# A change to a kernel

A Trainium2 kernel in raw Bass. Each change is traced through the code before it is run; then its result is given, and at the end why.

## The inputs

The reference program's inputs, by name, type and shape:

~~~text
L0_attn_x: float32 [4, 512, 128]
L0_attn_w_qkv: float32 [128, 384]
L0_attn_w_proj: float32 [128, 128]
L0_ffn_Wg: float32 [8, 128, 128]
L0_ffn_Wu: float32 [8, 128, 128]
L0_ffn_Wd: float32 [8, 128, 128]
L0_ffn_Wr: float32 [128, 8]
L0_ffn_temperature: float32 [1]
L1_attn_Wq: float32 [128, 128]
L1_attn_bq: float32 [128]
L1_attn_Wk: float32 [128, 128]
L1_attn_bk: float32 [128]
L1_attn_Wv: float32 [128, 128]
L1_attn_bv: float32 [128]
L1_attn_Wo: float32 [128, 128]
L1_attn_bo: float32 [128]
L1_ffn_router_w: float32 [32, 128]
L1_ffn_router_bias: float32 [32]
L1_ffn_gate_w: float32 [32, 128, 128]
L1_ffn_up_w: float32 [32, 128, 128]
L1_ffn_down_w: float32 [32, 128, 128]
L1_ffn_sgate_w: float32 [512, 128]
L1_ffn_sup_w: float32 [512, 128]
L1_ffn_sdown_w: float32 [128, 512]
~~~

## The kernel

This version passes the check below. Parts that the changes do not touch are left out, as marked.

~~~python
import math
from contextlib import ExitStack
import numpy as np
import concourse.bass as bass
from concourse import mybir
F32 = mybir.dt.float32
F32R = mybir.dt.float32r
U32 = mybir.dt.uint32
I32 = mybir.dt.int32
ALU = mybir.AluOpType
ACT = mybir.ActivationFunctionType
AX = mybir.AxisListType.X
P = 128
class Signal:
    def __init__(self, sem, step=1):
        self.sem, self.step, self.base = sem, step, 0
        self.inc = sem, step
    def __call__(self, n):
        return self.sem, self.base + n * self.step
    def ends(self, n):
        self.base += n * self.step
def build(nc, a, out):
    B, S, D = a["x"].shape
    T = B * S
    NT = T // P
    TB = S // P
    GW = 4 * P
    NG = T // GW
    PE, DVE, SCL, POOL, SP = nc.tensor, nc.vector, nc.scalar, nc.gpsimd, nc.sync
    with ExitStack() as ctx:
        def sb(name, shape, dt=F32, scope=ctx):
            return scope.enter_context(nc.sbuf_tensor(name, shape, dt))
        def signal(name, step=1):
            return Signal(ctx.enter_context(nc.semaphore(name)), step)
        banks = ctx.enter_context(nc.psum_tensor("banks", [P, 8, 512], F32))
        bank = [banks[:, n, :] for n in range(8)]
        x = sb("x", [P, NT, D])
        ROW = D + 12
        rows_x = sb("rows_x", [P, NT, ROW])
        xn = rows_x[:, :, 0:D]
        xnT = sb("xnT", [P, T])
        ident = sb("ident", [P, P])
        ident2 = sb("ident2", [P, 64])
        headmask = sb("headmask", [P, 16])
        blockones = sb("blockones", [P, P])
        iota_e = sb("iota_e", [P, 32])
        mhalf = sb("mhalf", [P, NT])
        ones, before = sb("ones", [P, P]), sb("before", [P, P])
        upto = sb("upto", [32, 64])
        steps64, full64 = sb("steps64", [32, 32]), sb("full64", [32, 32])
        own2, own64, row64, spare = sb("own2", [P, 2]), sb("own64", [P, 2]), sb("row64", [P, 1]), sb("spare", [P, P])
        zeros = sb("zeros", [P, ROW])
# ... lines 53 to 58 stand in the diff
        pool_const, dve_const = signal("pool_const"), signal("dve_const")
        n_small = [0]
        CENTER, LOWER, UPPER = 1.0 / math.e, 0.5 - math.log(4.0 / 3.0), 0.5
        xr = a["x"].rearrange("b (t p) d -> p (b t) d", p=P)
        def load_x(g):
            SP.dma_start(x[:, 4 * g:4 * g + 4, :], xr[:, 4 * g:4 * g + 4, :]).then_inc(*x_loaded[g].inc)
        load_x(0)
        load_x(1)
        def load_small(name, shape, src):
            t = sb(name, shape)
            SCL.dma_start(t[:], src).then_inc(*small_loaded.inc)
            n_small[0] += 1
            return t
        Wr0, temp = sb("Wr0", [D, 8]), sb("temp", [P, 1])
        SCL.dma_start(Wr0[:, :], a["Wr"]).then_inc(*route_loaded.inc)
        SCL.dma_start(temp[:, :], a["temp"].rearrange("(o a) -> o a", o=1).broadcast_to([P, 1])).then_inc(*route_loaded.inc)
        wqkv = load_small("wqkv", [D, 3 * D], a["wqkv"])
        wproj = load_small("wproj", [D, D], a["wproj"])
        Wr1 = load_small("Wr1", [D, 32], a["WrT"])
        rbias = load_small("rbias", [P, 32], a["rbias"].rearrange("(o a) -> o a", o=1).broadcast_to([P, 32]))
        wq1, wk1, wv1, wo1 = (load_small(n, [D, D], a[n]) for n in ("Wq", "Wk", "Wv", "Wo"))
        bq1, bk1, bv1 = (load_small(n, [D, 1], a[n].rearrange("(d o) -> d o", o=1)) for n in ("bq", "bk", "bv"))
        bo1 = load_small("bo", [P, D], a["bo"].rearrange("(o d) -> o d", o=1).broadcast_to([P, D]))
        smalls = small_loaded(n_small[0])
        def constants():
            POOL.memset(ident[:, :], 0.0).then_inc(*pool_const.inc)
            POOL.memset(ident2[:, :], 0.0).then_inc(*pool_const.inc)
            POOL.memset(headmask[:, :], 1.0).then_inc(*pool_const.inc)
            POOL.iota(iota_e[:, :], pattern=[[1, 32]], base=0, channel_multiplier=0,
                      allow_small_or_imprecise_dtypes=True).then_inc(*pool_const.inc)
            POOL.memset(ones[:, :], 1.0).then_inc(*pool_const.inc)
            POOL.memset(zeros[:, :], 0.0).then_inc(*pool_const.inc)
            POOL.iota(steps64[:, :], pattern=[[64, 32]], base=0, channel_multiplier=0,
                      allow_small_or_imprecise_dtypes=True).then_inc(*pool_const.inc)
            POOL.iota(full64[:, :], pattern=[[64, 32]], base=63, channel_multiplier=0,
                      allow_small_or_imprecise_dtypes=True).then_inc(*pool_const.inc)
            POOL.iota(own2[:, :], pattern=[[1, 2]], base=0, channel_multiplier=2,
                      allow_small_or_imprecise_dtypes=True).then_inc(*pool_const.inc)
            POOL.iota(spare[:, :], pattern=[[P, P]], base=4 * T, channel_multiplier=1,
                      allow_small_or_imprecise_dtypes=True).then_inc(*pool_const.inc)
            POOL.iota(rows_x[:, :, D + 4:D + 8], pattern=[[4 * P, NT], [1, 4]], base=0, channel_multiplier=4,
                      allow_small_or_imprecise_dtypes=True).then_inc(*pool_const.inc)
            POOL.wait_ge(*pool_const(11))
            POOL.affine_select(out=ident[:, :], in_=ident[:, :], compare_op=ALU.not_equal, fill=1.0,
                               base=0, pattern=[[-1, P]], channel_multiplier=1).then_inc(*pool_const.inc)
            for n, base in enumerate((0, -64)):
                POOL.affine_select(out=ident2[:, :], in_=ident2[:, :], compare_op=ALU.not_equal, fill=1.0,
                                   base=base, pattern=[[-1, 64]], channel_multiplier=1).then_inc(*pool_const.inc)
                POOL.wait_ge(*pool_const(13 + n))
            POOL.affine_select(out=headmask[:, :], in_=headmask[:, :], compare_op=ALU.is_ge, fill=0.0,
                               base=0, pattern=[[-8, 16]], channel_multiplier=1).then_inc(*pool_const.inc)
            POOL.wait_ge(*pool_const(15))
            POOL.affine_select(out=headmask[:, :], in_=headmask[:, :], compare_op=ALU.is_ge, fill=0.0,
                               base=7, pattern=[[8, 16]], channel_multiplier=-1).then_inc(*pool_const.inc)
            POOL.memset(mhalf[:, :], -0.5).then_inc(*pool_const.inc)
            POOL.affine_select(out=before[:, :], in_=ones[:, :], compare_op=ALU.is_ge, fill=0.0,
                               base=-1, pattern=[[1, P]], channel_multiplier=-1).then_inc(*pool_const.inc)
            POOL.wait_ge(*pool_const(18))
            for n in range(2):
                POOL.affine_select(out=upto[:, 32 * n:32 * n + 32], in_=ones[0:32, 0:32], compare_op=ALU.is_ge, fill=0.0,
                                   base=-n, pattern=[[1, 32]], channel_multiplier=-1).then_inc(*pool_const.inc)
                POOL.wait_ge(*pool_const(19 + n))
            DVE.memset(blockones[0:64, 0:64], 1.0).then_inc(*dve_const.inc)
            DVE.memset(blockones[0:64, 64:P], 0.0).then_inc(*dve_const.inc)
            DVE.memset(blockones[64:P, 0:64], 0.0).then_inc(*dve_const.inc)
            DVE.memset(blockones[64:P, 64:P], 1.0).then_inc(*dve_const.inc)
            DVE.memset(off_center[:, :], 0.5 - CENTER).then_inc(*dve_const.inc)
            DVE.wait_ge(*pool_const(9))
            DVE.tensor_scalar(row64[:, :], own2[:, 0:1], 0.5, None, ALU.mult).then_inc(*dve_const.inc)
            DVE.wait_ge(*dve_const(6))
            DVE.tensor_scalar(row64[64:P, :], row64[64:P, :], -64.0, None, ALU.add).then_inc(*dve_const.inc)
            DVE.tensor_scalar(own64[:, :], own2[:, :], 64.0, None, ALU.mult).then_inc(*dve_const.inc)
            for engine in (PE, SCL, DVE, POOL, SP):
                engine.wait_ge(*pool_const(20))
                engine.wait_ge(*dve_const(8))
        dve_chain, pool_chain = signal("dve_chain"), signal("pool_chain")
        links = {"dve": 0, "pool": 0}
        def DV(instruction):
            instruction.then_inc(*dve_chain.inc)
            links["dve"] += 1
            DVE.wait_ge(*dve_chain(links["dve"]))
        def PO(instruction):
            instruction.then_inc(*pool_chain.inc)
            links["pool"] += 1
            POOL.wait_ge(*pool_chain(links["pool"]))
        def keep_busy(n, b):
            for _ in range(n):
                PE.matmul(b[:, 0:3 * D], ident[:, :], wqkv[:, :], start=True, stop=True)
        def keep_warm(n, b):
            for _ in range(n):
                PE.matmul(b[:, 0:P], ident[:, :], ident[:, :], start=True, stop=True)
# ... lines 150 to 156 stand in the diff
                ts = range(4 * g, 4 * g + 4)
                DVE.wait_ge(*ready)
                for t in ts:
                    last = DVE.bn_stats(out=stats[:, t, :], in_=x[:, t, :])
                DV(last)
# ... lines 162 to 174 stand in the diff
                    last = DVE.tensor_scalar(xn[:, t, :], x[:, t, :], mv[:, t, 0:1], rstd[:, t:t + 1], ALU.subtract, ALU.mult)
                last.then_inc(*xn_ready.inc)
            def transposes(self, g, meanwhile=0, b=6):
                if self.turn[g]:
                    PE.wait_ge(*xT_ready(self.turn[g]))
                keep_busy(meanwhile, bank[6])
                PE.wait_ge(*xn_ready(self.turn[g] + 1))
                for t in range(4):
                    last = PE.transpose(bank[b][:, t * P:(t + 1) * P], xn[:, 4 * g + t, :], ident[:, :])
                last.then_inc(*xT_transposed.inc)
            def copy(self, g, b=6):
                SCL.wait_ge(*self.transposed(g))
                SCL.copy(xnT[:, g * GW:(g + 1) * GW], bank[b][:, :]).then_inc(*xT_ready.inc)
            def transposed(self, g):
# ... lines 189 to 195 stand in the diff
                self.w = sb(f"w{name}", [P, 3, P], F32, scope)
                self.high, self.low = (sb(f"w_{n}{name}", [P, 2, P], F32R, scope) for n in ("high", "low"))
        kept = [Expert(f"{n}") for n in range(4)]
        sg = [sb(f"sg{p}", [P, GW]) for p in range(2)]
        hT = [sb(f"hT{p}", [P, GW]) for p in range(2)]
        wtab = sb("wtab", [P, NT, 32])
        x_high_ready, x_low_ready = signal("x_high_ready"), signal("x_low_ready")
        expert_loaded = [signal(f"expert_loaded{n}", 16) for n in range(2)]
        w_high_ready, w_low_ready = signal("w_high_ready"), signal("w_low_ready")
        scaled_done, wtab_ready, sorted_low_ready = signal("scaled_done"), signal("wtab_ready"), signal("sorted_low_ready")
        gate_done, up_done, down_done = signal("gate_done"), signal("up_done"), signal("down_done")
        silu_done, hidden_done, added = signal("silu_done"), signal("hidden_done"), signal("added")
        logits_done = signal("logits_done")
        route_exp_in, route_exp_done = signal("route_exp_in"), signal("route_exp_done")
        r_home = sb("r_home", [P, 4, NT, 32])
        r = {n: r_home[:, i, :, :] for i, n in enumerate("abcd")}
        top = sb("top", [P, NT, 8])
        topi = sb("topi", [P, NT, 8], U32)
        topf = sb("topf", [P, NT, 8])
        red = {n: sb(f"red_{n}", [P, NT]) for n in ("a", "b", "c", "d")}
        class FFN0:
            E = 8
            PARTS = ((0, 1), (1, 2), (2, NG))
            @staticmethod
            def logits(g, norm):
                PE.wait_ge(*norm.ready(g))
                if g in (1, 2):
                    PE.wait_ge(*route_exp_in(g))
                for t in range(4 * g, 4 * g + 4):
                    last = PE.matmul(bank[7][:, 256 + t * 8:264 + t * 8], xnT[:, t * P:(t + 1) * P], Wr0[:, :], start=True, stop=True)
                last.then_inc(*logits_done.inc)
            @staticmethod
            def scalar_route(n):
                lo, hi = FFN0.PARTS[n]
                z, fb = (r[k][:, 4 * lo:4 * hi, 0:8] for k in "ad")
                SCL.wait_ge(*route_exp_in(n + 1))
                SCL.activation(z, z, ACT.Tanh, scale=0.5).then_inc(*route_exp_done.inc)
                SCL.wait_ge(*route_exp_done(3 * n + 1))
                SCL.activation(fb, z, ACT.Abs, scale=0.5, bias=off_center[:, 0:1]).then_inc(*route_exp_done.inc)
                SCL.wait_ge(*route_exp_done(3 * n + 2))
                SCL.activation(fb, fb, ACT.Tanh, scale=-1.0 / 0.6).then_inc(*route_exp_done.inc)
            @staticmethod
            def route(n):
                lo, hi = FFN0.PARTS[n]
                ids, N = slice(4 * lo, 4 * hi), 4 * (hi - lo)
                z, spot, w, fb = (r[k][:, ids, 0:8] for k in "abcd")
                total, none = (red[k][:, ids] for k in "ab")
                def all8(ap2):
                    return ap2.unsqueeze(2).broadcast_to([P, N, 8])
                DVE.wait_ge(*logits_done(hi))
                DVE.tensor_scalar(z, bank[7][:, 256 + 32 * lo:256 + 32 * hi].rearrange("p (t e) -> p t e", e=8), temp[:, 0:1], None,
                                  ALU.mult).then_inc(*route_exp_in.inc)
                yield "read"
                DVE.wait_ge(*route_exp_done(3 * n + 3))
                DV(DVE.tensor_scalar(w, fb, -1.0, 1.0, ALU.mult, ALU.add))
                DVE.reciprocal(w, w)
                DV(DVE.tensor_scalar(spot, z, 2.0 * LOWER - 1.0, None, ALU.is_ge))
                DV(DVE.scalar_tensor_tensor(out=fb, in0=fb, scalar=1.0, in1=w, op0=ALU.add, op1=ALU.mult))
                yield "powers"
                DVE.scalar_tensor_tensor(out=z, in0=z, scalar=2.0 * UPPER - 1.0, in1=spot, op0=ALU.is_le, op1=ALU.mult)
                DV(DVE.tensor_tensor(w, fb, fb, ALU.mult))
                DV(DVE.tensor_tensor(w, w, fb, ALU.mult))
                DV(DVE.tensor_tensor(w, w, z, ALU.mult))
                yield "cubes"
                DV(DVE.tensor_reduce(out=total, in_=w, axis=AX, op=ALU.add))
                DVE.tensor_scalar(none, total, 1e-8, None, ALU.is_lt)
                for t in range(4 * lo, 4 * hi):
                    last = DVE.max(out=top[:, t, :], in_=r["d"][:, t, 0:8])
                DV(last)
                yield "zone"
                for t in range(4 * lo, 4 * hi):
                    last = DVE.max_index(out=topi[:, t, :], in_max=top[:, t, :], in_values=r["d"][:, t, 0:8])
                DV(last)
                DV(DVE.tensor_copy(topf[:, ids, 0:2], topi[:, ids, 0:2]))
                yield "best"
                io = iota_e[:, 0:8].unsqueeze(1).broadcast_to([P, N, 8])
                DVE.tensor_tensor(z, io, all8(topf[:, ids, 0]), ALU.is_equal)
                DV(DVE.tensor_tensor(spot, io, all8(topf[:, ids, 1]), ALU.is_equal))
                DV(DVE.tensor_tensor(z, z, spot, ALU.add))
                DV(DVE.tensor_tensor(z, z, all8(none), ALU.mult))
# ... lines 276 to 301 left out
        class Routed:
            loaded = signal("routed_loaded", 16)
            w, scratch = sb("routed_w", [P, NE, 3 * P]), sb("routed_scratch", [P, 64 * P])
# ... lines 305 to 336 left out
        class Sorted:
            def __init__(self, name, scope, norm, splits, steps, ins, outs, following, output=None):
                def own_sb(n, shape, dt=F32):
                    return sb(f"{n}_{name}", shape, dt, scope)
                self.own_sb, self.scope, self.norm, self.following, self.output = own_sb, scope, norm, following, output
                self.splits, self.first, self.steps, self.ins, self.outs = splits, steps, steps + 4 * SHARED, ins, outs
                self.now = steps + 2 * SHARED
                self.so_far = own_sb("so_far", [P, NG + 1, NE])
                self.place, self.row_of = own_sb("place", [P, 4 * TOPK]), own_sb("row_of", [P, NG, 4 * TOPK], U32)
                self.taken, self.sums, self.start = own_sb("taken", [P, 2 * NE]), own_sb("sums", [P, 3, 2 * NE]), own_sb("start", [P, 3, NE])
                self.column, self.tiles_of, self.taken_row = own_sb("column", [32, 16]), own_sb("tiles_of", [32, 3, 32]), own_sb("taken_row", [P, NE])
                self.spread32 = product[0:32, :, :].rearrange("p t e -> p (t e)")[:, 0:4 * P].rearrange("p (c j) -> p c j", j=P)
                self.chosen, self.rows_of = own_sb("chosen", [P, NE]), own_sb("rows_of", [P, NE])
                self.within, self.opened = own_sb("within", [P, 2, 3, NE]), own_sb("opened", [P, 2, 3, NE])
                self.found, self.facts = own_sb("found", [P, 2, 3, 3, NE]), own_sb("facts", [P, 2, 4])
                self.power, self.whole = own_sb("power", [P, 4, TOPK]), own_sb("whole", [P, 4, TOPK])
                self.table = own_sb("table", [1, 2, 2, PAIRS_OF_TILES], I32)
                self.expert_at, self.spare_at, self.valid = (own_sb(n, [P, PAIRS_OF_TILES]) for n in ("expert_at", "spare_at", "valid"))
            VECTOR = ("variance", "normalised", "scores", "top", "hot", "counted", "weights", "rows")
            SOON = dict(variance=0, normalised=1, transposes=2, copy=3, logits=3, split=4, scores=4, top=4, hot=5, counted=5,
# ... lines 357 to 367 left out
            def pool_dispatch(self, g, power_ahead_of):
                POOL.wait_ge(*rows_ready(g + 1))
                for i in range(4 * TOPK):
                    if i in power_ahead_of:
                        self.norm.power(power_ahead_of[i])
                    POOL.indirect_dma_start(sorted_rows, bass.IndirectOffsetOnAxis(self.row_of[:, g, i:i + 1], 0),
                                            rows_x[:, 4 * g + i // TOPK, :], None).then_inc(*dispatched_of[g].inc)
            def vector_group(self, g, updated):
                ts, ids = range(4 * g, 4 * g + 4), slice(4 * g, 4 * g + 4)
                self.norm.statistics(g, updated[g])
                yield "variance"
# ... lines 379 to 422 left out
                DVE.scalar_tensor_tensor(out=self.row_of[:, g, :].rearrange("p (t n) -> p t n", n=TOPK), in0=experts, scalar=float(T),
# ... lines 424 to 456 left out
            def vector_first_table(self):
# ... lines 458 to 464 left out
                DVE.memset(self.facts[:, :, 2:3], float(ROWS))
# ... lines 466 to 477 left out
                DV(DVE.tensor_scalar(taken[:, :], sums[:, 1, :], float(FIRST_TILES), None, ALU.min))
# ... lines 479 to 511 left out
            def vector_facts(self, facts_of_tile, V):
# ... lines 513 to 532 left out
                DV(DVE.scalar_tensor_tensor(out=facts[:, :, 3], in0=facts[:, :, 1], scalar=-float(ROWS), in1=own64[:, :], op0=ALU.mult, op1=ALU.add))
                last = DVE.scalar_tensor_tensor(out=facts[:, :, 1], in0=facts[:, :, 0], scalar=float(T), in1=facts[:, :, 3], op0=ALU.mult, op1=ALU.add)
# ... lines 535 to 1011 left out
        def ffn0(updated, outer, norm, srt=None, following=None):
# ... lines 1013 to 1016 left out
            ys = [sb(f"ys{p}_{name}", [P, GW], F32, inner) for p in range(2)]
# ... lines 1018 to 1058 left out
            def pool_engine():
# ... lines 1060 to 1087 left out
                if srt:
                    POOL.wait_ge(*zeroed(NE))
                    for g, power_ahead_of in enumerate(({6: 1}, {4: 2}, {3: 3}, {})):
                        srt.pool_dispatch(g, power_ahead_of)
# ... lines 1092 to 1142 left out
            def vector_engine():
# ... lines 1144 to 1178 left out
                for s in range(now):
# ... lines 1180 to 1205 left out
                    for g in groups_at(s, "variance"):
                        assert next(pieces[g]) == "variance"
# ... lines 1208 to 1300 left out
        def attn0(updated, scope, norm):
            def own(name, shape):
                return sb(name, shape, F32, scope)
# ... lines 1304 to 1311 left out
            qS = sb("qS", [STACK + H, NG4, T], F32R, scope)
# ... lines 1313 to 1375 left out
            def turn(signal_of_turn, n, b):
# ... lines 1377 to 1402 left out
            def pool_engine():
# ... lines 1404 to 1425 left out
                for n in range(5):
                    for b in range(B):
                        POOL.wait_ge(*turn(scaled_ready, n + 1, b))
# ... lines 1429 to 1445 left out
            def scalar_engine():
# ... lines 1447 to 1492 left out
                for n in range(5):
                    for b in range(B):
                        if n:
                            SCL.wait_ge(*turn(next_ready, n, b))
                        SCL.mul(scaled[b][:, :, 0:M], A[b][:, :, 0:M], 0.84375)
                    for b in range(B):
                        SCL.wait_ge(*turn(Q_ready, n + 1, b))
# ... lines 1500 to 1529 left out
            def vector_engine():
# ... lines 1531 to 1637 left out
                for n in range(6):
                    for b in range(B):
                        DVE.wait_ge(*turn(AA_mm, n + 1, b))
# ... lines 1641 to 1644 left out
                    for b in range(B):
                        DVE.wait_ge(*turn(QQ_mm, n + 1, b))
                        if n < 5:
                            DVE.wait_ge(*turn(part_ready, n + 1, b))
                            combine(A[b][:, :, 0:M], product(b)[:, :, 0:M], -0.25, A_part[b][:, :, :], ALU.add)
                        DVE.wait_ge(*turn(Q_ready, n + 1, b))
                        combine(y[b], y_part[b][:, :, :], 2.75, product(b)[:, :, M:TC],
                                ALU.add).then_inc(*next_ready.inc)
                        DVE.wait_ge(*turn(next_ready, n + 1, b))
# ... lines 1654 to 1692 left out
            def tensor_engine():
# ... lines 1694 to 1793 left out
                def scores1(i):
                    b, t, h = i // 8, i // 2 % 4, i % 2
                    if i < 2:
                        PE.wait_ge(*turn(next_ready, 6, 0))
# ... lines 1798 to 1808 left out
                for n in range(6):
                    for b in range(B):
                        if n == 0:
                            PE.wait_ge(*y_ready(b + 1 if b < 2 else B))
                        else:
                            PE.wait_ge(*turn(next_ready, n, b))
                        times(b, A[b], slice(0, TC), AA_mm)
                    for b in range(B):
                        if n == 5 and b > 1:
                            scores1(b - 2)
                        PE.wait_ge(*turn(Q_ready, n + 1, b))
                        times(b, Q[b], slice(0, TC), QQ_mm)
                def landmark_values(b):
                    PE.wait_ge(*turn(next_ready, 6, max(b, 2)))
# ... lines 1823 to 1828 left out
                def turn_maxima(b, half):
# ... lines 1830 to 1832 left out
                    else:
                        PE.wait_ge(*turn(next_ready, 6, 3))
# ... lines 1835 to 1882 left out
                        for i in AHEAD[b][piece]:
                            scores1(i)
                    def turned(n):
                        if TURNED[b][n]:
                            turn_maxima(*TURNED[b][n])
                    if b < B:
                        scores_turned(b, 0)
                        scores_turned(b, 1)
                    ahead(0)
                    if b:
                        values1(b - 1, 1)
                    if b < B:
                        scores_turned(b, 2)
                        scores_turned(b, 3)
                    ahead(1)
                    if b == B:
                        keep_busy(1, bank[0])
                    if b:
                        spread1(b - 1)
                    if b < B:
                        scores_turned(b, 4)
                    ahead(2)
                    turned(0)
                    if b < B:
                        scores_turned(b, 5)
                    ahead(3)
                    if b == B:
                        keep_busy(1, bank[0])
                    if b:
                        output(b - 1)
                    if b < B:
                        scores_turned(b, 6)
                    ahead(4)
                    turned(1)
                    if b < B:
                        scores_turned(b, 7)
                    ahead(5)
                    if b < B:
                        values1(b, 0)
                    turned(2)
            sync_engine()
            pool_engine()
            scalar_engine()
            vector_engine()
            tensor_engine()
            done = [res_done(b + 1) for b in range(B)]
            for signal_of_b in (q_mm, k_mm, v_mm, q_ready, k_ready, v_ready):
                signal_of_b.ends(B)
            res_done.ends(B)
            return done
        def attn1(earlier, outer, norm, srt):
            inner = outer.enter_context(ExitStack())
            def own(name, shape):
                return sb(name, shape, F32, inner)
            NW = 2 * S // P - 1
            HALVES = [range(0, NW, 2), range(1, NW, 2)]
            WA = len(HALVES[0])
            SC = 1.0 / math.sqrt(8.0)
            Ew, EwT = ([own(f"{n}{h}", [P, len(HALVES[h]), P]) for h in range(2)] for n in ("Ew", "EwT"))
            mw, sw = own("mw", [P, B, NW]), own("sw", [P, B, NW])
            oT, qT, kT = zip(*([own(f"{n}{p}", [P, S]) for n in ("oT", "qT1", "kT1")] for p in range(2)))
            vw1 = own("vw1", [P, (NW + 1) * D])
            own("returns", [P, 8 * P])
            vw = [own("vw0", [P, (NW + 1) * D]), vw1]
            sc_mm, mw_ready, ew_ready, ew_scaled = (signal(n) for n in ("sc_mm", "mw_ready", "ew_ready", "ew_scaled"))
            sums_ready, ew_divided = signal("sums_ready"), signal("ew_divided")
            ewT_mm, ewT_ready, ov_mm, oT_ready, po_mm = (signal(n) for n in ("ewT_mm", "ewT_ready", "ov_mm", "oT_ready", "po_mm"))
            done = [res_done(b + 1) for b in range(B)]
            steps = 4 * SHARED
            LATE = dict(normalised=2, transposes=3, copy=3, logits=4, split=4, scores=4, top=5, hot=5, counted=5, exp=5, rank=6,
                        weights=6, rows=6, low=7)
            FIRST_TABLE = (0, 1, 2)
            now = srt.now
            LAST = B - 1
            def pool_engine():
                norm.power(1)
                earlier.pool_pair(2)
                earlier.pool_pair(3)
                srt.norm.power(0)
                POOL.wait_ge(*xn_ready(srt.norm.turn[0] + 1))
# ... lines 1963 to 1970 stand in the diff
                    SCL.wait_ge(*q_mm(b + 1))
                    SCL.activation(qT[b % 2][:, :], bank[0][:, :], ACT.Identity, bias=bq1[:, 0:1], scale=SC).then_inc(*q_ready.inc)
                def evict_k(b):
                    SCL.wait_ge(*k_mm(b + 1))
                    SCL.activation(kT[b % 2][:, :], bank[1][:, :], ACT.Identity, bias=bk1[:, 0:1]).then_inc(*k_ready.inc)
                def evict_v(b, parts=(0, 1)):
                    for h, n in ((0, 4), (1, NW - 4)):
                        if h not in parts:
                            continue
                        SCL.wait_ge(*v_mm(2 * b + h + 1))
                        SCL.copy(vw[b % 2][:, 4 * h * D:(4 * h + n) * D], bank[2 + h][:, 0:n * P]).then_inc(*v_ready.inc)
                def exp(b, h):
                    SCL.wait_ge(*mw_ready(2 * b + h + 1))
                    if b > 0:
                        SCL.wait_ge(*ewT_mm(2 * b + h - 1))
                    for k in range(len(HALVES[h])):
                        w = WA * h + k
                        last = SCL.activation(Ew[h][:, k, :], bank[h][:, k * P:(k + 1) * P], ACT.Exp, bias=mw[:, b, w:w + 1],
                                              accum_out=sw[:, b, w:w + 1])
                    last.then_inc(*ew_ready.inc)
                def evict(b, h):
                    SCL.wait_ge(*ewT_mm(2 * b + h + 1))
                    if b > 0:
                        SCL.wait_ge(*ov_mm(2 * b + h - 1))
                    SCL.copy(EwT[h][:, :, :].rearrange("p w q -> p (w q)"), bank[2 + h][:, 0:len(HALVES[h]) * P]).then_inc(*ewT_ready.inc)
                def averages(b):
                    bo, o = bank[4 + b % 2], oT[b % 2]
                    SCL.wait_ge(*ov_mm(2 * b + 2))
                    if b > 1:
                        SCL.wait_ge(*res_done(b - 1))
                    SCL.activation(o[:, 0:64], bo[:, 0:64], ACT.Identity, bias=bv1[:, 0:1])
                    SCL.activation(o[:, 64:S - 64], bo[:, 64:S - 64], ACT.Identity, bias=bv1[:, 0:1], scale=0.5)
                    SCL.activation(o[:, S - 64:S], bo[:, S - 64:S], ACT.Identity, bias=bv1[:, 0:1]).then_inc(*oT_ready.inc)
                SCL.wait_ge(*bias_ready(1))
                SCL.activation(primed[:, :], off_center[:, :], ACT.Exp)
                evict_q(0)
                evict_k(0)
                evict_v(0, (0,))
                def divide(b, h):
                    SCL.wait_ge(*sums_ready(2 * b + h - 1))
                    for k in range(len(HALVES[h])):
                        w = WA * h + k
                        last = SCL.mul(Ew[h][:, k, :], Ew[h][:, k, :], sw[:, b, w:w + 1])
                    last.then_inc(*ew_divided.inc)
                exp(0, 0)
                exp(0, 1)
                evict_v(0, (1,))
                evict(0, 0)
                evict(0, 1)
                norm.copy(1)
                averages(0)
                SCL.wait_ge(*earlier.back_here[2])
                evict_q(1)
                evict_k(1)
                evict_v(1)
                srt.norm.copy(0)
                exp(1, 0)
                exp(1, 1)
                srt.scalar_exp(0)
                divide(1, 0)
                divide(1, 1)
                evict(1, 0)
                evict(1, 1)
                srt.scalar_split(0)
                averages(1)
                norm.copy(2, 7)
                evict_q(2)
                evict_k(2)
                evict_v(2)
                for b in (2, 3):
                    exp(b, 0)
                    exp(b, 1)
                    srt.norm.copy(b - 1)
                    divide(b, 0)
                    divide(b, 1)
                    srt.scalar_exp(b - 1)
                    if b == 2:
                        norm.copy(3)
                    evict(b, 0)
                    if b == 2:
# ... lines 2051 to 2066 left out
            def vector_engine():
# ... lines 2068 to 2104 left out
                routed_piece(0, "variance")
# ... lines 2106 to 2118 left out
                routed_piece(1, "variance")
                for b in (2, 3):
# ... lines 2121 to 2134 left out
                    routed_piece(b, "variance")
# ... lines 2136 to 2295 left out
        with ExitStack() as scope:
            updated = ffn0([s(1) for s in x_loaded], scope, norms[0], following=norms[1])
        clear_sorted_rows(range(EARLY))
        with ExitStack() as scope:
            updated = attn0(updated, scope, norms[1])
        with ExitStack() as scope:
            one = Sorted("0", scope, norms[3], NG, 32, 3, 9, norms[4])
            ffn0(updated, scope, norms[2], srt=one)
        with ExitStack() as scope:
            two = Sorted("1", scope, norms[5], 0, 0, 0, 0, None, out.rearrange("b (t p) d -> p (b t) d", p=P))
            attn1(one, scope, norms[4], two)
# ... lines 2307 to 2338 left out
~~~

## The check

Each version is built for the chip and then run in the instruction-level simulator with its race detector on. The run must end, and the outputs must be finite and agree with the reference within bounds. A version can fail by a data race, a semaphore race, a deadlock, NaN or inf, wrong values, a read of memory that it has not written, or a refusal by the build. The simulator fills memory that was never written with NaN and refuses most reads of bytes that still belong to an earlier tile. The race detector takes semaphore waits and drains, with what follows from them, as order. Queue order serves between TensorE's matmuls and transposes, except in the row-tile case below; on another engine it does not order a compute instruction's write after an earlier compute instruction's read, whatever the distance. It also counts as data races, when nothing orders them, two engines on one PSUM bank and 32-partition quadrant, reads included; two matmuls from different row tiles of one tiling mode into one bank and quadrant; and two Pool instructions in which different Q7 cores both read or both write the same 16 partitions, the cores being counted from each operand's start partition. A wait on an engine's compute instruction covers its earlier compute instructions. Most reads of SBUF or PSUM bytes last written under another tensor's name are refused, padding included.

## Change 1, to the kernel above

~~~diff
--- before.py
+++ after.py
@@ -53,6 +53,7 @@
         off_center, primed = sb("off_center", [P, 1]), sb("primed", [P, 1])
         stats = sb("stats", [P, NT, 6])
         mv = sb("mv", [P, NT, 2])
+        half_var, guess, square = sb("half_var", [P, 4]), sb("guess", [P, 4]), sb("square", [P, 4])
         rstd = sb("rstd", [P, NT])
         x_loaded = [signal(f"x_loaded{g}", 16) for g in range(NG)]
         small_loaded, route_loaded = signal("small_loaded", 16), signal("route_loaded", 16)
@@ -150,7 +151,8 @@
         var_ready, rstd_ready, xn_ready = signal("var_ready"), signal("rstd_ready"), signal("xn_ready")
         xT_transposed, xT_ready = signal("xT_transposed"), signal("xT_ready")
         class Norm:
-            def __init__(self, first, order=None, turn=None):
+            def __init__(self, first, order=None, turn=None, rooted=()):
+                self.rooted = rooted
                 self.first, self.order = first, order or range(first, first + NG)
                 self.turn = turn or self.order
             def statistics(self, g, ready):
@@ -162,13 +164,28 @@
                 for t in ts:
                     last = DVE.bn_aggr(out=mv[:, t, :], in_=stats[:, t, :])
                 DV(last)
-                DVE.tensor_scalar(rstd[:, 4 * g:4 * g + 4], mv[:, 4 * g:4 * g + 4, 1], 1e-5, None, ALU.add).then_inc(*var_ready.inc)
+                variance = DVE.tensor_scalar(rstd[:, 4 * g:4 * g + 4], mv[:, 4 * g:4 * g + 4, 1], 1e-5, None, ALU.add)
+                if g in self.rooted:
+                    DV(variance)
+                    self.root(g)
+                else:
+                    variance.then_inc(*var_ready.inc)
+            def root(self, g):
+                v, y = rstd[:, 4 * g:4 * g + 4], guess[:, :]
+                DVE.tensor_scalar(half_var[:, :], v, -0.5, None, ALU.mult)
+                DV(DVE.tensor_scalar(y.bitcast(I32), v.bitcast(I32), 1, None, ALU.arith_shift_right))
+                DV(DVE.tensor_scalar(y.bitcast(I32), y.bitcast(I32), -1.0, float(0x5f3759df), ALU.mult, ALU.add))
+                for n in range(3):
+                    DV(DVE.tensor_tensor(square[:, :], y, y, ALU.mult))
+                    DV(DVE.tensor_tensor(square[:, :], square[:, :], half_var[:, :], ALU.mult))
+                    DV(DVE.scalar_tensor_tensor(out=y if n < 2 else v, in0=square[:, :], scalar=1.5, in1=y, op0=ALU.add, op1=ALU.mult))
             def power(self, g):
                 r = rstd[:, 4 * g:4 * g + 4]
                 POOL.wait_ge(*var_ready(self.order[g] + 1))
                 POOL.tensor_tensor(r, r, mhalf[:, 4 * g:4 * g + 4], ALU.pow).then_inc(*rstd_ready.inc)
             def normalise(self, g):
-                DVE.wait_ge(*rstd_ready(self.order[g] + 1))
+                if g not in self.rooted:
+                    DVE.wait_ge(*rstd_ready(self.order[g] + 1))
                 if self.first:
                     DVE.wait_ge(*norms[self.first // NG - 1].transposed(g))
                 for t in range(4 * g, 4 * g + 4):
@@ -189,7 +206,7 @@
                 return xT_transposed(self.turn[g] + 1)
             def ready(self, g):
                 return xT_ready(self.turn[g] + 1)
-        norms = [Norm(NG * n) for n in range(4)] + [Norm(16, (16, 17, 19, 20), (16, 17, 19, 21)), Norm(20, (18, 21, 22, 23), (18, 20, 22, 23))]
+        norms = [Norm(NG * n) for n in range(4)] + [Norm(16, (16, 17, 19, 20), (16, 17, 19, 21)), Norm(20, (18, 21, 22, 23), (18, 20, 22, 23), (2, 3))]
         x_high, x_low = sb("x_high", [P, T], F32R), sb("x_low", [P, T], F32R)
         class Expert:
             def __init__(self, name, scope=ctx):
@@ -1963,8 +1980,8 @@
                 norm.power(2)
                 norm.power(3)
                 srt.pool_dispatch(0, {4: 1})
-                srt.pool_dispatch(1, {3: 2})
-                srt.pool_dispatch(2, {1: 3})
+                srt.pool_dispatch(1, {})
+                srt.pool_dispatch(2, {})
                 srt.pool_dispatch(3, {})
             def scalar_engine():
                 def evict_q(b):
~~~

### Trace

**Step 1. The diff, hunk by hunk.**
- Hunk 1 adds three fp32 SBUF tensors, `half_var`, `guess` and `square`, each `[P, 4]`, in the `ctx` scope.
- Hunk 2 gives `Norm` a `rooted` tuple, `()` by default.
- Hunk 3: `statistics` either increments `var_ready` or, for a rooted group, chains on `dve_chain` and calls `root(g)`. `root` rewrites `rstd[:, 4g:4g+4]`. `normalise` drops the `rstd_ready` wait for rooted groups.
- Hunk 4: `norms[5]` gets `rooted=(2, 3)`, with `order` (18, 21, 22, 23) unchanged.
- Hunk 5: `srt.pool_dispatch(1, {})` and `(2, {})` no longer call `power(2)` and `power(3)`.

**Step 2. Allocation.** Data grows by 3 x 16 = 48 bytes per partition, plus any padding. The total cannot be formed from the printed lines. The growth is small. The names are allocated before every scoped tensor, so scoped tensors keep their places relative to one another, including the unread `own("returns", ...)`.

**Step 3. Semaphore counts for `var_ready` and `rstd_ready`.** `norms[4]` holds positions 16, 17, 19, 20 and `norms[5]` holds 18, 21, 22, 23.
- Before the change, groups 2 and 3 of `norms[5]` make increments 23 and 24 of `var_ready`. These are the last two, and they vanish.
- Pool in `attn1` runs `norm.power(1)`, waiting for 18, and `srt.norm.power(0)`, waiting for 19. It then runs `norm.power(2)` for 20, `norm.power(3)` for 21, and `power(1)` inside dispatch 0 for 22.
- After the change `var_ready` stops at 22, and the highest printed wait is 22.
- `rstd_ready` likewise ends at 22. `normalise(1)` of `norms[5]` waits for 21+1 = 22.

Could a missing increment shift a later position? Nothing follows position 23 in `norms`, so no count moves. Both `power` calls and both waits on their results are gone together. No wait remains without its increment.

**Step 4. Deadlock by new waits.** `DV` increments `dve_chain`, raises `links["dve"]`, and waits for that number on DVE. Each rooted group adds 1 (`variance`) + 2 + 9 = 12 links, 24 in all. Each wait is met by an instruction issued just before it on the same queue. Pool's dispatch 1 still waits `rows_ready(2)`, and dispatch 2 waits `rows_ready(3)`. DVE no longer depends on Pool to normalise these groups, so the dependency graph only loses edges.

**Step 5. Order inside `root`.** The queue is taken to give no order; only waits count.
- `variance` writes `rstd[:, 8:12]` for g=2, and `DV(variance)` waits on it. The reads of `v` then follow.
- `DVE.tensor_scalar(half_var...)` has no `DV`. The shift just behind it has one, and a wait on an engine's compute instruction covers its earlier compute ones. Its first reader is the second product, two links later. That closes it.
- The shift writes `guess` and is waited on. The int multiply-add reads and writes the same `guess` elements in place, and is waited on.
- For n=0: `square = y*y`, waited on; `square *= half_var`, waited on; `y = (square+1.5)*y`, waited on. For n=1 it is the same.
- For n=2 the output is `v`. The earlier reads of `v` lie many waits back, and the write is waited on before `root` returns.
- For g=3 the same three scratch tensors are reused. Every reader from g=2 was covered by the final `DV` of g=2. The scratch is touched only by DVE.
- `normalise` reads `rstd` after that final `DV`, so the removed `rstd_ready` wait is replaced for this data.

**Step 6. What else did the removed wait order?** `rstd_ready(23)` also told DVE that Pool had finished its compute instructions up to `power(2)`.
- Normalise(2) writes `xn`, part of `rows_x`. Its PE readers are the transposes of `norms[4]` group 2. `self.first` is 20, so `norms[20 // 4 - 1]` = `norms[4]`, and `transposed(2)` waits for `xT_transposed(20)`. The line is kept.
- Indirect DMAs read `rows_x` of their own group. Dispatch(1), which preceded the old `power(2)`, reads group 1; normalise(2) and normalise(3) write groups 2 and 3. The bytes are disjoint.
- The earlier dispatches, those of `norms[3]`, read group 2. `norms[4]`'s normalise already overwrote that group, and its waits are untouched.
- `row_of[:, g, ...]` has its own columns for each group, so no reuse arises.
- Pool work ahead of dispatch 0, including `earlier.pool_pair(2)` and `(3)`, is still ordered for DVE by `rstd_ready(22)` through the kept `power(1)`. Between that and the removed powers, the printed Pool function only issues dispatches.

Could `rstd` itself be shared with Pool? Pool's last access to columns 8:12 is `norms[4].power(2)`. `norms[4].normalise(2)` waits for its completion with `rstd_ready(20)`. Position 22 of `norms[5]` lies behind that on DVE, and chain waits intervene. Pool's `power(1)` touches columns 4:8 only.

**Step 7. Arithmetic.** The input is v = variance + 1e-5, positive.
- The shift by 1 is on int32 views. The Trainium skill's DVE page on scalar operands and raw-bit mode says raw mode passes the bits intact and takes an immediate as a raw pattern. The code passes the Python integer `1`, so a raw 1 is the natural encoding. An fp32-encoded 1.0 would saturate the shift; the printed lines do not show the builder's encoding.
- The next instruction, `-1.0 * i + 0x5f3759df`, runs in fp32 because its operators are arithmetic. For v=1, i = 0x1fc00000, about 5.33e8, and the constant is about 1.597e9. Rounding costs at most about a hundred units in an integer near 1.06e9. In the guess's mantissa of 2^23 that is about 1e-5, which is harmless in a seed that is off by up to 3.4 %. The result is below 2^31.
- Newton: the error goes from 3.4e-2 to about 1.7e-3, then 4.5e-6, then fp32 rounding. The form `(−0.5·v·y² + 1.5)·y` has the correct sign. At v = 1e-5, y is near 316 and y² near 1e5, with no overflow.

**Step 8. Operand legality.** All operands are in SBUF, `[P, 4]`, 4-byte, starting at partition 0. Two-input operations therefore share a start quadrant. The int32 views match in width. `I32` is defined at the top. `scalar_tensor_tensor` with `ADD` then `MULT` is already used in `route`. The bitcast method on an access pattern is not shown in the printed lines, which is a small residual risk.

**Step 9. Weighing.** No count is left unmet, every new dependency has a chain wait, and the mathematics converges to fp32 precision. The riskiest new access is normalise's read of `rstd[:, 8:12]` without `rstd_ready`. The `DV(...)` around the third Newton step closes it. The shift's immediate encoding and the unprinted lines are the remaining doubts. The forecast is that the version passes.

Verdict before the run: it passes the check (chance of passing: 85 in 100).

### Result

The version passed the check. It also gave the right result on a Trainium2 chip.

## Why change 1 passed

A near version deadlocked:

~~~text
DeadlockException: Deadlock detected!
simulate(): machine quiescent with 14 timeline(s) still parked — deadlock:
  Core 0: PL is stuck at I-11802 (TensorTensor, kernel.py:185): var_ready (Sem110) is 22 and must be >= 24. Everything found on this core that adds to it has run; DVE I-12245 (TensorScalarPtr, kernel.py:167) is the last in program order.
  Core 0: PE is stuck at I-16243 (Matmult, kernel.py:887): tile_loaded1 (Sem147) is 1024 and must be >= 1152. ACT I-14491 (DMACopy, kernel.py:783) would add 16, but comes 6 instructions after I-14475, where ACT is stuck; 47 more instructions would add to it.
[cut]
~~~

From that version to this one:

~~~diff
--- before.py
+++ after.py
@@ -1982,5 +1982,5 @@
                 srt.pool_dispatch(0, {4: 1})
                 srt.pool_dispatch(1, {})
-                srt.pool_dispatch(2, {1: 3})
+                srt.pool_dispatch(2, {})
                 srt.pool_dispatch(3, {})
             def scalar_engine():
~~~

The easiest break was the semaphore count. `rooted` (2, 3) makes `statistics` skip `variance.then_inc(*var_ready.inc)` for two groups, so every `power` call for them must go. With `order` (18, 21, 22, 23), those groups owned `var_ready` increments 23 and 24. The rest sum to 22. The last printed Pool wait on `var_ready` is now in `srt.pool_dispatch(0, {4: 1})`, where `power(1)` waits for 21 + 1 = 22.

`srt.pool_dispatch(2, {})` keeps this right. The near version had `{1: 3}` there, so Pool ran `power(3)` and waited for 23 + 1 = 24. The message says exactly this: PL at a `TensorTensor`, `var_ready` 22, "must be >= 24", with nothing left to add. The parked PE and ACT are likely downstream.

The removed `rstd_ready` wait is replaced on DVE. `DV(variance)` and the chained `root`, whose last `DV` covers the write to `v`, stand before `normalise` reads `rstd`. `normalise` still waits for `transposed(g)` before it overwrites `xn`. The rule, that a wait needs as many increments as it names, comes from the code and the message.

The trace in hindsight. Step 3 decided it: it recounted positions 18, 21, 22 and 23, found increments 23 and 24 gone, and found the highest remaining wait at 22. The message's 22 and 24 agree. Step 5 closed the data order that replaces `rstd_ready`.

Step 6 is false in "Dispatch(1), which preceded the old `power(2)`": with `{3: 2}` the call stood inside dispatch 1, before the DMA of i = 3, so only i = 0, 1 and 2 preceded it. Its conclusion stands, since dispatch 1 reads group 1 and the rooted groups are 2 and 3.

The result settles the doubts left in steps 7 and 8, the shift immediate's encoding and the bitcast; the chip also gave the right result. Step 2 rested on an allocation total that is not printed.

To carry over. When work for some groups moves off an engine and its semaphore increments go with it, list every call on the other engine that still waits for those groups, including calls passed indirectly as dictionary entries, and compare the highest wait with the increments left. Then check that waits on the new engine cover the data that the removed wait ordered.
